# Rescheduling the attention-to-FFN seam: earlier layernorms, interleaved shared-expert work, second half of the shared down-projection placed after the routed experts

A Trainium2 kernel in raw Bass, reviewed for correctness before it was run.

## The reference

~~~python
import numpy as np
import jax
import jax.numpy as jnp
def _softmax(x, axis=-1):
    return jax.nn.softmax(x, axis=axis)
def _gelu(x):
    return jax.nn.gelu(x, approximate=True)
def _silu(x):
    return jax.nn.silu(x)
def _sigmoid(x):
    return jax.nn.sigmoid(x)
def _layernorm(x, axis=-1, eps=1e-05):
    m = jnp.mean(x, axis=axis, keepdims=True)
    v = jnp.var(x, axis=axis, keepdims=True)
    return (x - m) / jnp.sqrt(v + eps)
def _scatter_add(tgt, idx, src, axis=0):
    return tgt.at[idx].add(src)
def _segment_sum(src, seg, n):
    return jax.ops.segment_sum(src, seg, n)
kernel_name = 'mk_xattn_ffn_d1_seqx_r4_3b9cda'
def setup_inputs(seed: int=0):
    np.random.seed(seed)
    _w = jnp.asarray
    def _rec_inputs():
        import jax
        import jax.numpy as jnp
        _rk = jax.random.key(seed)
        x = -0.0002928 + 1 * jax.random.normal(jax.random.fold_in(_rk, 1), (8, 256, 512), jnp.float32)
        _lenS = 256 - jax.random.randint(jax.random.fold_in(_rk, 7), (8,), 0, max(1, 256 // 4) + 1, jnp.int32)
        _lenS2 = 256 - jax.random.randint(jax.random.fold_in(_rk, 8), (8,), 0, max(1, 256 // 4) + 1, jnp.int32)
        _ctx_2048P = jax.random.normal(jax.random.fold_in(_rk, 11), (8, 16, 512), jnp.float32)
        _ctx_2048c = jax.random.dirichlet(jax.random.fold_in(_rk, 511), 0.3 * jnp.ones((16,), jnp.float32), (8, 256))
        _ctx_2048t = jnp.einsum('bsk,bkd->bsd', _ctx_2048c, _ctx_2048P)
        _ctx_2048t = _ctx_2048t * jax.lax.rsqrt(jnp.mean(jnp.square(_ctx_2048t)) + 1e-12) * 0.953939
        ctx_2048 = -1.39393e-06 + 0.999914 * (_ctx_2048t + 0.3 * jax.random.normal(jax.random.fold_in(_rk, 611), (8, 256, 512), jnp.float32))
        _validS = jnp.arange(256)[None, :] < _lenS[:, None]
        _validS2 = jnp.arange(256)[None, :] < _lenS2[:, None]
        _causal = jnp.tril(jnp.ones((256, 256), dtype=bool))
        mask_Bx1x2048_fk1 = jnp.where(jnp.ones((8, 1, 512), dtype=bool), 1.0, 0.0).astype(jnp.float32)
        return (x, ctx_2048, mask_Bx1x2048_fk1)
    x, ctx_2048, mask_Bx1x2048_fk1 = _rec_inputs()
    def _L0_xattn_setup():
        import math
        import jax, jax.numpy as jnp
        import numpy as np
        SIZE = 256
        HEADS = 16
        HEAD_DIM = SIZE // HEADS
        B, T, S = (2, 512, 512)
        NEG = 1000000.0
        key = jax.random.key(seed)
        ks = jax.random.split(key, 10)
        target = jax.random.normal(ks[0], (B, SIZE, T), dtype=jnp.float32)
        source = jax.random.normal(ks[1], (B, SIZE, S), dtype=jnp.float32)
        target_mask = (jax.random.uniform(ks[2], (B, 1, T)) > 0.1).astype(jnp.float32)
        source_mask = (jax.random.uniform(ks[3], (B, 1, S)) > 0.1).astype(jnp.float32)
        scale = 1.0 / math.sqrt(SIZE)
        Wq = jax.random.normal(ks[4], (SIZE, SIZE), dtype=jnp.float32) * scale
        Wk = jax.random.normal(ks[5], (SIZE, SIZE), dtype=jnp.float32) * scale
        Wv = jax.random.normal(ks[6], (SIZE, SIZE), dtype=jnp.float32) * scale
        bq = jax.random.normal(ks[7], (SIZE,), dtype=jnp.float32) * 0.01
        bk = jax.random.normal(ks[8], (SIZE,), dtype=jnp.float32) * 0.01
        bv = jax.random.normal(ks[9], (SIZE,), dtype=jnp.float32) * 0.01
        return {'target': target, 'source': source, 'target_mask': target_mask, 'source_mask': source_mask, 'Wq': Wq, 'bq': bq, 'Wk': Wk, 'bk': bk, 'Wv': Wv, 'bv': bv}
    _L0_xattn_all = _L0_xattn_setup()
    _L0_xattn_in = {k: v for k, v in _L0_xattn_all.items() if k in ('Wq', 'bq', 'Wk', 'bk', 'Wv', 'bv')}
    del _L0_xattn_all
    def _L0_ffn_setup():
        import jax, jax.numpy as jnp
        import numpy as np
        B, S, H, I, E, NS, TOPK = (2, 256, 512, 352, 8, 1, 2)
        SCALE = 1.0
        key = jax.random.key(seed)
        ks = jax.random.split(key, 8)
        init = lambda k, shp: jax.random.normal(k, shp, dtype=jnp.float32) * 0.02
        return dict(x=jax.random.normal(ks[0], (B, S, H), dtype=jnp.float32), router_w=init(ks[1], (E, H)), shared_gate=init(ks[2], (I, H)), shared_up=init(ks[3], (I, H)), shared_down=init(ks[4], (H, I)), w_gate=init(ks[5], (E, I, H)), w_up=init(ks[6], (E, I, H)), w_down=init(ks[7], (E, H, I)))
    _L0_ffn_all = _L0_ffn_setup()
    _L0_ffn_in = {k: v for k, v in _L0_ffn_all.items() if k in ('router_w', 'shared_gate', 'shared_up', 'shared_down', 'w_gate', 'w_up', 'w_down')}
    del _L0_ffn_all
    return {'x': x, 'ctx_2048': ctx_2048, 'mask_Bx1x2048_fk1': mask_Bx1x2048_fk1, 'L0_xattn_Wq': _L0_xattn_in['Wq'], 'L0_xattn_bq': _L0_xattn_in['bq'], 'L0_xattn_Wk': _L0_xattn_in['Wk'], 'L0_xattn_bk': _L0_xattn_in['bk'], 'L0_xattn_Wv': _L0_xattn_in['Wv'], 'L0_xattn_bv': _L0_xattn_in['bv'], 'L0_ffn_router_w': _L0_ffn_in['router_w'], 'L0_ffn_shared_gate': _L0_ffn_in['shared_gate'], 'L0_ffn_shared_up': _L0_ffn_in['shared_up'], 'L0_ffn_shared_down': _L0_ffn_in['shared_down'], 'L0_ffn_w_gate': _L0_ffn_in['w_gate'], 'L0_ffn_w_up': _L0_ffn_in['w_up'], 'L0_ffn_w_down': _L0_ffn_in['w_down']}
def reference(x, ctx_2048, mask_Bx1x2048_fk1, L0_xattn_Wq, L0_xattn_bq, L0_xattn_Wk, L0_xattn_bk, L0_xattn_Wv, L0_xattn_bv, L0_ffn_router_w, L0_ffn_shared_gate, L0_ffn_shared_up, L0_ffn_shared_down, L0_ffn_w_gate, L0_ffn_w_up, L0_ffn_w_down):
    import jax
    import jax.numpy as jnp
    def _L0_xattn_ref(target, source, target_mask, source_mask, Wq, bq, Wk, bk, Wv, bv):
        import math
        import jax, jax.numpy as jnp
        import numpy as np
        SIZE = 256
        HEADS = 16
        HEAD_DIM = SIZE // HEADS
        B, T, S = (2, 512, 512)
        NEG = 1000000.0
        b, _, t = target.shape
        s = source.shape[-1]
        q = jnp.einsum('oc,bct->bot', Wq, target) + bq[None, :, None]
        k = jnp.einsum('oc,bcs->bos', Wk, source) + bk[None, :, None]
        v = jnp.einsum('oc,bcs->bos', Wv, source) + bv[None, :, None]
        q = q.reshape(b, HEADS, HEAD_DIM, t)
        k = k.reshape(b, HEADS, HEAD_DIM, s)
        v = v.reshape(b, HEADS, HEAD_DIM, s)
        dot = jnp.einsum('bhdt,bhds->bhts', q, k) / math.sqrt(HEAD_DIM)
        mask = target_mask[:, :, :, None] * source_mask[:, :, None, :]
        dot = mask * dot - (1.0 - mask) * NEG
        amap = jax.nn.softmax(dot, axis=-1) * mask
        out = jnp.einsum('bhts,bhds->bhdt', amap, v)
        return out.reshape(b, HEADS * HEAD_DIM, t)
    def _L0_ffn_ref(x, router_w, shared_gate, shared_up, shared_down, w_gate, w_up, w_down):
        import jax, jax.numpy as jnp
        import numpy as np
        B, S, H, I, E, NS, TOPK = (2, 256, 512, 352, 8, 1, 2)
        SCALE = 1.0
        Bs, Ss, Hs = x.shape
        flat = x.reshape(-1, Hs)
        N = flat.shape[0]
        g = flat @ shared_gate.T
        u = flat @ shared_up.T
        shared_out = jax.nn.sigmoid(g) * u @ shared_down.T
        logits = flat @ router_w.T
        weights = jax.nn.softmax(logits, axis=-1)
        top_w, top_idx = jax.lax.top_k(weights, TOPK)
        top_w = top_w * SCALE
        comb = jnp.zeros_like(weights).at[jnp.arange(N)[:, None], top_idx].add(top_w)
        xb = flat.astype(jnp.bfloat16)
        wg = w_gate.astype(jnp.bfloat16)
        wu = w_up.astype(jnp.bfloat16)
        wd = w_down.astype(jnp.bfloat16)
        ge = jnp.einsum('nh,eih->nei', xb, wg)
        ue = jnp.einsum('nh,eih->nei', xb, wu)
        he = jax.nn.sigmoid(ge) * ue
        de = jnp.einsum('nei,ehi->neh', he, wd)
        routed = (comb.astype(jnp.bfloat16)[:, :, None] * de).astype(jnp.float32).sum(axis=1)
        return x + shared_out.reshape(Bs, Ss, Hs) + routed.reshape(Bs, Ss, Hs)
    x = x + _L0_xattn_ref(_layernorm(x, axis=-1), ctx_2048, mask_Bx1x2048_fk1, mask_Bx1x2048_fk1, L0_xattn_Wq, L0_xattn_bq, L0_xattn_Wk, L0_xattn_bk, L0_xattn_Wv, L0_xattn_bv)
    x = x + _L0_ffn_ref(_layernorm(x, axis=-1), L0_ffn_router_w, L0_ffn_shared_gate, L0_ffn_shared_up, L0_ffn_shared_down, L0_ffn_w_gate, L0_ffn_w_up, L0_ffn_w_down)
    return x
_drawn_inputs = setup_inputs
def setup_inputs(seed=0):
    import zlib
    import numpy as np
    out = dict(_drawn_inputs(seed))
    spreads = {}
    factors = {'L0_xattn_bv': 7.111,
     'L0_ffn_router_w': 6.552,
     'L0_ffn_shared_gate': 24.332,
     'L0_ffn_w_gate': 8.0,
     'L0_ffn_w_up': 5.625,
     'L0_ffn_w_down': 5.622}
    for name, (base, spread) in spreads.items():
        noise = np.random.default_rng([zlib.crc32(name.encode()), seed]).standard_normal(out[name].shape)
        drawn = base * np.exp(spread * noise) if base else spread * noise
        out[name] = jnp.asarray(drawn.astype(out[name].dtype))
    for name, factor in factors.items():
        out[name] = (out[name] * factor).astype(out[name].dtype)
    return out
~~~

## The kernel before

This version passed the check below.

Parts that the change does not touch are left out, as marked.

~~~python
import concourse.bass as bass
from concourse import mybir
from contextlib import ExitStack
F32 = mybir.dt.float32
BF = mybir.dt.bfloat16
U32 = mybir.dt.uint32
I32 = mybir.dt.int32
ALU = mybir.AluOpType
ACT = mybir.ActivationFunctionType
AX = mybir.AxisListType
B = 8
T = 512
NU = 16
NG = 32
NE = 8
NTILE = 23
NX = 105
NK = 108
QP = (0, 0, 1, 1, 0, 2)
KP = (0, 1, 0, 1, 2, 0)
SP = (0, .4, 2.0, 2.8)
STP = (.8, 1.2, 1.6, 2.4)
AVP = 3.2
IW = (128, 128, 96)
class Queue:
    def __init__(self):
        self.items = []
    def at(self, when, emit):
        self.items.append((when, len(self.items), emit))
    def run(self, eng):
# ... lines 31 to 39 left out
def xattn_moe(nc, x, ctx, mask, maskc, wqkv, bqk, bv, sg, su, sd, wg, wu, wd, out):
    prt = nc.dram_tensor("scr_parts", (NU, 2, 128, 3, T), BF, kind="Internal").ap()
    auxq = nc.dram_tensor("scr_auxq", (B, 9, T), BF, kind="Internal").ap()
    auxk = nc.dram_tensor("scr_auxk", (B, 12, T), BF, kind="Internal").ap()
    sums = nc.dram_tensor("scr_sums", (NU, 8, T), F32, kind="Internal").ap()
    recs = nc.dram_tensor("scr_recs", (NU, 128, 32), F32, kind="Internal").ap()
    xs = nc.dram_tensor("scr_xs", (256 * NTILE, T), BF, kind="Internal").ap()
    ys = nc.dram_tensor("scr_ys", (256 * NTILE, T), BF, kind="Internal").ap()
    stack = ExitStack()
    with stack:
        def sb(name, shape, dt):
            return stack.enter_context(nc.sbuf_tensor(name, shape, dt))
        def sem(name):
            return stack.enter_context(nc.semaphore(name))
        X = sb("X", [128, 16, T], F32)
        ident = sb("ident", [128, 128], F32)
        identb = sb("identb", [128, 128], BF)
        SW = sb("SW", [128, 4384], F32)
# ... lines 58 to 61 left out
        BIG = sb("BIG", [128, 8, 4352], BF)
        big = BIG[:, :, :].rearrange("p e n -> p (e n)")
        QK = big[:, 0:24576].rearrange("p (a b c d) -> p a b c d", a=3, b=2, c=8)
        late = big[:, 24576:34816].bitcast(F32)
        VT = late[:, 0:4096].rearrange("p (a b c d) -> p a b c d", a=2, b=4, c=16)
        FB = late[:, 4096:5120].rearrange("p (a t) -> p a t", a=2)
        E = sb("E", [128, 4, 4, T], F32)
        CT = sb("CT", [128, 2, 2, T], F32)
        XN = sb("XN", [128, 2, 2, T], F32)
        WP = sb("WP", [128, 3072], F32)
        WQ = WP[:, 0:1536].rearrange("p (a b c) -> p a b c", a=3, b=2)
        PT = WP[:, 1536:3072].bitcast(BF).rearrange("p (a b c) -> p a b c", a=2, b=3)
        ML = sb("ML", [128, 2, 4, T], F32)
        MB, U, A = ML[:, 0, 0:2, :], ML[:, 0, 2:4, :], ML[:, 1, 0:2, :]
# ... lines 76 to 79 left out
        TM = sb("TM", [128, B, 32], F32)
        zero = sb("zero", [128, 1], F32)
        mhalf = sb("mhalf", [128, 4], F32)
        MX = sb("MX", [128, 2, 16], F32)
        NR = sb("NR", [128, 16], F32)
        NMP = sb("NMP", [128, 2, 4, 12], BF)
        NT = sb("NT", [12, T], BF)
        SM = sb("SM", [128, 32], F32)
        RC = sb("RC", [128, 32], F32)
        ST6 = sb("ST6", [128, 4, 6], F32)
        MV = sb("MV", [128, 4, 2], F32)
        VE = sb("VE", [128, 4], F32)
        R0 = sb("R0", [128, 4], F32)
        RT = sb("RT", [128, 4], F32)
        RR = sb("RR", [128, 2, 4], F32)
        NMR = sb("NMR", [128, 2, 4], F32)
        iotai = sb("iotai", [128, NTILE], I32)
        iotaf = sb("iotaf", [128, NTILE], F32)
        rev8 = sb("rev8", [128, 8], F32)
        M8 = sb("M8", [128, 16, 2], F32)
        SL = sb("SL", [128, 2, 16], U32)
        ET = sb("ET", [128, NTILE], I32)
        PS = stack.enter_context(nc.psum_tensor("PS", [128, 8, T], F32))
        AVB, MIS = 6, 7
        misb = PS[0:12, MIS, :].bitcast(BF)
        qkf = QK[:, :, :, :, :].rearrange("p a b c d -> p (a b c d)")
        ef = E[:, :, :, :].rearrange("p a b c -> p (a b c)")
        MK = ef[:, 1536:1568]
        Z = ef[:, 1568:1664].rearrange("p (k t) -> p k t", k=3)
        ZP = ef[:, 1664:1808].bitcast(BF).rearrange("p (r k t) -> p r k t", r=3, k=3)
        yT = [E[:, b, :, :] for b in range(4)]
        TH = WP[:, 2048:3072].rearrange("p (a n) -> p a n", a=2)
        Y = [CT[:, :, :, :].rearrange("p a b n -> p (a b) n"), XN[:, :, :, :].rearrange("p a b n -> p (a b) n")]
        YBF = [YB0[:, 0:4, :], YB0[:, 4:8, :]] + [ML[:, 0, 2 * i:2 * i + 2, :].rearrange("p a t -> p (a t)").bitcast(BF)
                                                  .rearrange("p (a t) -> p a t", a=4) for i in range(2)]
        HS = WP[:, 0:2048].rearrange("p (r a n) -> p r a n", r=2, a=2)
        HS2 = ML[:, 1, :, :]
        at = [0]
        def table(shape, dt=F32, rows=128):
            n = 1
            for k in shape:
                n *= k
            v = late[0:rows, at[0]:at[0] + n]
            at[0] += n
            if dt is not F32:
                v = v.bitcast(dt)
            return v if len(shape) == 1 else v.rearrange("p (a b) -> p a b", a=shape[0])
        LG = table([T], rows=8)
        LT, LE = table([4, 8]), table([4, 8])
        LM, LS = table([4]), table([4])
        EQ = table([4, 8])
        OH = [table([16, 8]), table([16, 8])]
        MM, PF, TT, S0, S1, PO = (table([16, 8]) for _ in range(6))
        NI = table([8], I32)
        TC, I0, I1, BX = (table([8]) for _ in range(4))
        SF = table([16])
        CM = table([NTILE, 8])
        EF = table([NTILE])
# ... lines 138 to 141 left out
        XS = [cf[:, 1024 * i:1024 * i + 1024].rearrange("p (a n) -> p a n", a=2) for i in range(2)]
        XT = [cf[:, 2048 + 1024 * i:3072 + 1024 * i].rearrange("p (k n) -> p k n", k=4) for i in range(2)]
        YS = [xf[:, 1024 * i:1024 * i + 1024].rearrange("p (a n) -> p a n", a=2) for i in range(2)]
        HE = [xf[:, 2048 + 768 * i:2816 + 768 * i].rearrange("p (k n) -> p k n", k=3) for i in range(2)]
        GB = E[:, 0, 0:4, :].rearrange("p a t -> p (a t)").bitcast(BF).rearrange("p (a t) -> p a t", a=8)
        def qb(u):
            return (u % 3 - 1) % 3
        s = {n: sem(n) for n in (
            "we", "fill", "fz", "tr", "M", "rt", "sc", "yb", "xt", "xte", "g2", "th2", "h2", "d2", "de2", "ga",
            "w1", "w2", "tm", "fr0", "fr1", "pt0", "pt1",
            "w", "sw", "msk", "ax", "axw", "id", "vt1", "cst", "S", "mx", "nm", "nmt", "nmc", "ST", "ex", "av",
            "ave", "mm", "me", "qk", "vv", "vs", "fr", "pt", "sr", "rc", "rw", "rb", "a", "lnA", "lnP", "lnB", "xn",
# ... lines 154 to 233 left out
        def pool_setup(e):
# ... lines 235 to 242 left out
            e.affine_select(out=identb[:, :], in_=identb[:, :], compare_op=ALU.not_equal, fill=1.0, base=0,
                            pattern=[[-1, 128]], channel_multiplier=1).then_inc(s["id"], 1)
            e.iota(iotai[:, :], [[1, NTILE]], base=0, channel_multiplier=0).then_inc(s["id"], 1)
            e.wait_ge(s["id"], 5)
            e.tensor_copy(iotaf[:, :], iotai[:, :]).then_inc(s["id"], 1)
# ... lines 248 to 266 left out
        def norm(n, tA, tP, tB, tN):
# ... lines 268 to 295 left out
                dch.step(e, e.tensor_tensor(rr, r, t, ALU.mult))
                e.scalar_tensor_tensor(NMR[:, n % 2, 0:k], MV[:, 0:k, 0], -1.0, rr, ALU.mult, ALU.mult)\
                    .then_inc(s["lnB"], 1)
            def normalise(e):
                e.wait_ge(s["lnB"], n + 1)
                if n < 8:
                    if n >= 2:
                        e.wait_ge(s["mm"], mi["q", 2 * n - 3] + 1)
                    dst = XN[:, n % 2, :, :]
                else:
                    if n >= 10:
                        e.wait_ge(s["gu"], tuse[n - 10] + 1)
                        e.wait_ge(s["ba"], n - 9)
                        e.wait_ge(s["yb"], n - 9)
                    else:
                        e.wait_ge(s["mm"], len(uses))
                    dst = Y[n % 2]
                for i in range(k):
                    ins = e.activation(dst[:, i, :], X[:, x0 + i, :], ACT.Identity,
                                       bias=NMR[:, n % 2, i:i + 1], scale=RR[:, n % 2, i:i + 1])
                ins.then_inc(s["xn"], 1)
            dve.at(tA, stage_a)
            pool.at(tP, stage_p)
            dve.at(tB, stage_b)
            act.at(tN, normalise)
        def project_qk(w, i):
            b, o = w // 2, w % 2
            name = ("qk"[i], w)
            t0 = mt[name]
            def mm(kt):
                def emit(e):
                    if kt == 0:
                        e.wait_ge(s["me"], mi[name])
                        if i == 0:
                            e.wait_ge(s["xn"], b + 1)
                        else:
                            e.wait_ge(s_ct[b % 2], 16 * (b // 2 + 1))
                        if w == 0:
                            e.wait_ge(s["w1"], 16) if i else e.wait_ge(s["w"], 32)
                    src = XN[:, b % 2, kt, :] if i == 0 else CT[:, b % 2, kt, :]
                    ins = e.matmul(PS[:, MIS, :], WQ[:, i, kt, 128 * o:128 * o + 128], src,
                                   start=(kt == 0), stop=(kt == 1))
                    if kt == 1:
                        ins.then_inc(s["mm"], 1)
                return emit
            pe.at(t0, mm(0))
            pe.at(t0 + 4 / 32, mm(1))
            def evac(e):
                e.wait_ge(s["mm"], mi[name] + 1)
                if w:
                    e.wait_ge(s["fr%d" % i], w)
                if w == 0 and i == 0:
                    e.wait_ge(s["w"], 32)
                    e.activation(bqkc[:, 0:2], bqkc[:, 0:2], ACT.Copy, scale=0.25).then_inc(s["c1"], 1)
# ... lines 350 to 357 left out
            def split(e):
                chain = dch if early else pch
                e.wait_ge(s["me"], mi[name] + 1)
                e.wait_ge(s_mb[b % 2], 16 * (b // 2 + 1))
                if w == 0:
# ... lines 363 to 366 left out
                if not early and 2 * w + i > 1:
                    if i:
                        e.wait_ge(s["pt0"], w + 1) if w >= 2 else e.wait_ge(s["pt1"], w)
                    else:
                        e.wait_ge(s["pt1"], w)
                e.tensor_tensor(t1, FB[:, i, :], MB[:, b % 2, :], ALU.mult).then_inc(fr, 1)
                e.wait_ge(fr, w + 1)
# ... lines 374 to 383 left out
        def load_unit(w):
            b = w // 2
            def emit(e):
# ... lines 387 to 393 left out
                for i, parts in ((0, QP), (1, KP)):
                    dst = QK[:, qb(w), i, :, :]
                    src = prt[w, i].rearrange("(h d) r t -> r d h t", d=16)
                    for j in range(6):
                        e.dma_start(dst[16 * j:16 * j + 16], src[parts[j]]).then_inc(done, 16)
                e.dma_start(QK[96:105, qb(w), 0, :, :],
                            auxq[b].rearrange("r (o t) -> r o t", o=1).broadcast_to([9, 8, T])).then_inc(done, 16)
# ... lines 401 to 403 left out
        def project_v(w):
# ... lines 405 to 407 left out
            def mm(j):
                def emit(e):
                    if j == 0:
                        e.wait_ge(s["me"], mi[name])
                        e.wait_ge(s_ct[b % 2], 16 * (b // 2 + 1))
                        if w == 0:
# ... lines 414 to 423 left out
            def evac(e):
                e.wait_ge(s["mm"], mi[name] + 1)
                if w == 0:
                    e.wait_ge(s["cst"], 32)
# ... lines 428 to 438 left out
            def scale(e):
                e.wait_ge(s["vv"], w + 1)
                e.wait_ge(s["me"], mi[name] + 1)
                for j in range(2):
                    st = 2 * half + j
# ... lines 444 to 448 left out
        def load_ctx(b):
            def emit(e):
                e.wait_ge(s["mm"], mi["v", 2 * b - 3] + 1)
                load_source(e, b)
                e.wait_ge(s["fr0"], 2 * b - 2)
                e.wait_ge(s["fr1"], 2 * b - 2)
                load_mask(e, b)
            sp.at(mt["v", 2 * b - 3] + 4 / 32, emit)
        def scores_max(g):
            u, h0 = g // 2, 4 * (g % 2)
            t0 = g / 2 - 1
            for n in range(16):
                hh, tt = n // 4, n % 4
                N = 16 * g + n
# ... lines 463 to 475 left out
            def split(e):
# ... lines 477 to 481 left out
                if g >= 2:
                    e.wait_ge(s["mm"], mi["n", g - 2] + 1)
                p = NMP[:, g % 2, :, :]
                r = NR[:, :].rearrange("p (t h) -> p t h", t=4)
# ... lines 486 to 491 left out
            def turn(e):
                e.wait_ge(s["me"], mi["n", g])
                e.wait_ge(s["nm"], g + 1)
                if g == 0:
# ... lines 496 to 500 left out
            def evac(e):
                e.wait_ge(s["mm"], mi["n", g] + 1)
                if g:
                    e.wait_ge(s_nl[(g - 1) % 2], 16 * ((g - 1) // 2 + 1))
                e.activation(NT[:, :], misb[:, 0:T], ACT.Copy).then_inc(s["me"], 1)
                e.wait_ge(s["me"], mi["n", g] + 1)
                e.wait_ge(s_ld[u % 3], 14 * 16 * (u // 3 + 1))
                e.dma_start(QK[NX:NK, qb(u), 0, h0:h0 + 4, :], NT[:, :]).then_inc(s_nl[g % 2], 16)
# ... lines 509 to 570 left out
        def finish_unit(u):
# ... lines 572 to 580 left out
            def recip(e):
# ... lines 582 to 587 left out
                e.tensor_tensor(RC[:, :], RC[:, :], TM[:, b, :], ALU.mult).then_inc(s["rc"], 1)
            dve.at(t0 + 14.9 / 32, recip)
            def spread(e):
                e.wait_ge(s["rc"], u + 1)
# ... lines 592 to 595 left out
                e.dma_start(RB[:, :], recs[u].rearrange("(h o c) t -> h o (c t)", o=1, c=16)
                            .broadcast_to([8, 16, T])).then_inc(s["rb"], 16)
            sp.at(t0 + 16.5 / 32, spread)
            def add(e):
                e.wait_ge(s["rb"], 16 * (u + 1))
# ... lines 601 to 604 left out
                e.tensor_tensor(X[:, u, :], X[:, u, :], RB[:, :], ALU.add).then_inc(s["a"], 1)
            pool.at(t0 + 24 / 32, add)
        norm(0, -12, -12, -11, -11)
        norm(1, -1.5, -1.45, -1.4, -1.35)
        for b in range(2, B):
            norm(b, 2 * b - 5 + .70, 2 * b - 5 + .75, 2 * b - 4 + .31, 2 * b - 4 + .40)
        for w in range(NU):
            project_qk(w, 0)
            project_qk(w, 1)
            project_v(w)
            load_unit(w)
        for b in range(2, B):
            load_ctx(b)
        for g in range(NG):
            scores_max(g)
            attend(g)
        for u in range(NU):
            finish_unit(u)
        seq = []
        for blk in range(4):
            seq += [("T", blk, 0), ("T", blk, 1)]
            if blk:
                seq.append(("R", blk - 1))
            seq.append(("G", blk, 2))
        seq += [("G", 0, 0), ("R", 3), ("G", 0, 1), ("C",)]
        for blk in range(4):
            nxt = [("G", blk + 1, 0), ("G", blk + 1, 1)] if blk < 3 else []
            for nt in range(4):
                if nt in (0, 2) and nxt:
                    seq.append(nxt.pop(0))
                seq.append(("D", blk, nt))
        guq = [q for q in seq if q[0] in "TG"]
        gi = {q: i for i, q in enumerate(guq)}
        tq = {q: i for i, q in enumerate([q for q in guq if q[0] == "T"])}
        hq = {q: i for i, q in enumerate([q for q in guq if q[0] == "G"])}
        dq = {q: i for i, q in enumerate([q for q in seq if q[0] in "RDC"])}
        tuse = {blk: gi["T", blk, 1] for blk in range(4)}
        base, dt_ = 17.0, 1 / 32
        def when(item):
            return base + seq.index(item) * dt_
        def wait_pair(e, q):
            i = gi[q] - 2
            if i >= 0:
                p = guq[i]
                if p[0] == "T":
                    e.wait_ge(s["te"], tq[p] + 1)
                else:
                    e.wait_ge(s["h"], hq[p] + 1)
        def bc(ap, n=4):
            return ap.rearrange("p (a o) -> p a o", o=1).broadcast_to([128, n, 8])
        def turn_block(blk, j):
            item = ("T", blk, j)
            pair = 2 * (gi[item] % 2)
            def mm(e):
                if blk == 0 and j == 0:
                    e.wait_ge(s["mx"], 16 * NG)
                    e.wait_ge(s["ex"], 8 * NG)
                    e.wait_ge(s["ave"], NG)
                    e.wait_ge(s["me"], len(uses))
                wait_pair(e, item)
                e.wait_ge(s["xn"], 8 + blk + 1)
                for k in (2 * j, 2 * j + 1):
                    for nt in range(4):
                        ins = e.transpose(PS[:, pair + k % 2, 128 * nt:128 * nt + 128],
                                          Y[blk % 2][:, nt, 128 * k:128 * k + 128], ident[:, :])
                ins.then_inc(s["gu"], 1)
            pe.at(when(item), mm)
            def evac(e):
                e.wait_ge(s["gu"], gi[item] + 1)
                if blk == 0 and j == 0:
                    e.wait_ge(s["av"], 4 * NG)
                e.activation(yT[blk][:, 2 * j:2 * j + 2, :], PS[:, pair:pair + 2, :], ACT.Copy).then_inc(s["te"], 1)
            act.at(when(item) + .5 * dt_, evac)
        def shared_gate_up(blk, it):
            item = ("G", blk, it)
            pair = 2 * (gi[item] % 2)
            w = IW[it]
            def mm(e):
                wait_pair(e, item)
                e.wait_ge(s["te"], 2 * (blk + 1))
                if blk == 0:
                    e.wait_ge(s["sw"], 48)
                wide = w + 8 if it == 2 else w
                for k in range(4):
                    e.matmul(PS[0:wide, pair, :], sgw[:, k, 128 * it:128 * it + wide], yT[blk][:, k, :],
                             start=(k == 0), stop=(k == 3))
                for k in range(4):
                    ins = e.matmul(PS[0:w, pair + 1, :], suw[:, k, 128 * it:128 * it + w], yT[blk][:, k, :],
                                   start=(k == 0), stop=(k == 3))
                ins.then_inc(s["gu"], 1)
            pe.at(when(item), mm)
            def tanh(e):
                e.wait_ge(s["gu"], gi[item] + 1)
                if it == 2:
                    if blk:
                        e.wait_ge(s["dn"], dq["R", blk - 1] + 1)
                    else:
                        e.wait_ge(s["av"], 4 * NG)
                    e.activation(LG, PS[96:104, pair, :], ACT.Copy).then_inc(s["lg"], 1)
                if hq[item] >= 2:
                    e.wait_ge(s["h"], hq[item] - 1)
                else:
                    e.wait_ge(s_pw[0], 16 * NU)
                    e.wait_ge(s_pw[1], 16 * NU)
                e.activation(TH[0:w, hq[item] % 2, :], PS[0:w, pair, :], ACT.Tanh, scale=0.5).then_inc(s["th"], 1)
            act.at(when(item) + .5 * dt_, tanh)
            def hidden(e):
                e.wait_ge(s["th"], hq[item] + 1)
                if it == 2:
                    e.wait_ge(s["lg"], blk + 1)
                    e.wait_ge(s["a"], NU)
                    dst = HS2[0:w, blk, :]
                else:
                    if blk >= 2:
                        e.wait_ge(s["dn"], dq["D", blk - 2, 3] + 1)
                    else:
                        e.wait_ge(s["mm"], len(uses))
                        e.wait_ge(s_pw[0], 16 * NU)
                    dst = HS[0:w, blk % 2, it, :]
                e.scalar_tensor_tensor(dst, TH[0:w, hq[item] % 2, :], 1.0, PS[0:w, pair + 1, :],
                                       ALU.add, ALU.mult).then_inc(s["h"], 1)
            dve.at(when(item) + .7 * dt_, hidden)
        def router(blk):
            item = ("R", blk)
            r = dq[item]
            bank = 4 + r % 4
            t = slice(4 * blk, 4 * blk + 4)
            def mm(e):
                e.wait_ge(s["lg"], blk + 1)
                if r >= 4:
                    e.wait_ge(s["de"], r - 3)
                for nt in range(4):
                    ins = e.transpose(PS[:, bank, 8 * nt:8 * nt + 8], LG[:, 128 * nt:128 * nt + 128],
                                      ident[0:8, 0:8])
                ins.then_inc(s["dn"], 1)
            pe.at(when(item), mm)
            def top2(e):
                e.wait_ge(s["dn"], r + 1)
                e.wait_ge(s["de"], r)
                e.wait_ge(s["av"], 4 * NG)
                e.tensor_copy(LT, PS[:, bank, 0:32].rearrange("p (a b) -> p a b", a=4)).then_inc(s["de"], 1)
                e.wait_ge(s["de"], r + 1)
                dch.step(e, e.tensor_reduce(LM, LT, AX.X, ALU.max))
                e.tensor_tensor(LE, LT, bc(LM), ALU.subtract).then_inc(s["le"], 1)
# ... lines 749 to 766 left out
        def route():
# ... lines 768 to 773 left out
            def mm(e):
                e.wait_ge(s["M"], 1)
                e.wait_ge(s["tr"], 4)
                if r >= 4:
                    e.wait_ge(s["de"], r - 3)
                m = MM.rearrange("p a b -> p (a b)")
                e.matmul(PS[:, bank, 0:128], tri, m, start=True, stop=True)
                e.matmul(PS[:, bank, 128:256], ones, m, start=True, stop=True).then_inc(s["dn"], 1)
            pe.at(when(item), mm)
            def slots(e):
                st = dch.step
                e.wait_ge(s["dn"], r + 1)
                e.wait_ge(s["de"], r)
                e.tensor_copy(PF, PS[:, bank, 0:128].rearrange("p (a b) -> p a b", a=16))
                e.tensor_copy(TT, PS[:, bank, 128:256].rearrange("p (a b) -> p a b", a=16)).then_inc(s["de"], 1)
                e.wait_ge(s["de"], r + 1)
                def running(src, a, b, n):
                    d = 1
# ... lines 792 to 809 left out
                for i in range(2):
                    st(e, e.tensor_tensor(OH[i], OH[i], PO, ALU.mult))
                    st(e, e.tensor_reduce(SF, OH[i], AX.X, ALU.add))
                    st(e, e.tensor_copy(SL[:, i, :], SF))
                st(e, e.tensor_tensor(CM, bc(iotaf[:, :], NTILE),
                                      inc.rearrange("p (o a) -> p o a", o=1).broadcast_to([128, NTILE, 8]),
                                      ALU.is_ge))
                st(e, e.tensor_reduce(EF, CM, AX.X, ALU.add))
                e.tensor_scalar(ET[:, :], EF, 7.0, None, ALU.min).then_inc(s["rt"], 1)
            dve.at(when(item) + .7 * dt_, slots)
            def scatter(e):
                e.wait_ge(s["rt"], 1)
# ... lines 822 to 827 left out
                for i in range(5, 8):
                    load_expert(i)(e)
            pool.at(when(item) + .8 * dt_, scatter)
        def constants(e):
            e.wait_ge(s["av"], 4 * NG)
            e.memset(tri, 1.0).then_inc(s["tr"], 1)
            e.memset(ones, 1.0).then_inc(s["tr"], 1)
            e.wait_ge(s["tr"], 2)
            e.affine_select(out=tri, in_=tri, compare_op=ALU.is_gt, fill=0.0, base=0,
                            pattern=[[1, 128]], channel_multiplier=-1).then_inc(s["tr"], 2)
        pool.at(base - .01, constants)
        def shared_down(blk, nt):
            item = ("D", blk, nt)
            r = dq[item]
            bank = 4 + r % 4
            def mm(e):
                if nt == 0:
                    e.wait_ge(s["h"], hq["G", blk, 1] + 1)
                if r >= 4:
                    e.wait_ge(s["de"], r - 3)
                n = slice(128 * nt, 128 * nt + 128)
                for it in range(3):
                    h = HS2[0:96, blk, n] if it == 2 else HS[:, blk % 2, it, n]
                    ins = e.matmul(PS[:, bank, :], h, sdw[0:IW[it], it, :], start=(it == 0), stop=(it == 2))
                ins.then_inc(s["dn"], 1)
            pe.at(when(item), mm)
            def evac(e):
                e.wait_ge(s["dn"], r + 1)
                e.wait_ge(s["ba"], blk + 1)
                acc = X[:, 4 * blk + nt, :]
                e.scalar_tensor_tensor(acc, PS[:, bank, :], 0.5, acc, ALU.mult, ALU.add).then_inc(s["de"], 1)
            dve.at(when(item) + .7 * dt_, evac)
        def add_base(blk):
            def f(e):
                e.wait_ge(s["xn"], 8 + blk + 1)
                for nt in range(4):
                    ins = e.tensor_tensor(X[:, 4 * blk + nt, :], X[:, 4 * blk + nt, :], Y[blk % 2][:, nt, :], ALU.add)
                ins.then_inc(s["ba"], 1)
            return f
        def narrow(blk):
            def f(e):
                e.wait_ge(s["xn"], 8 + blk + 1)
                if blk >= 2:
                    e.wait_ge(s["ave"], NG)
                    e.wait_ge(s_u[0], 80 * NU)
                    e.wait_ge(s_u[1], 80 * NU)
                e.activation(YBF[blk], Y[blk % 2], ACT.Copy).then_inc(s["yb"], 1)
            return f
        for q in seq:
            if q[0] == "T":
                turn_block(q[1], q[2])
            elif q[0] == "G":
                shared_gate_up(q[1], q[2])
            elif q[0] == "R":
                router(q[1])
            elif q[0] == "D":
                shared_down(q[1], q[2])
            else:
                route()
        norm(8, 15.70, 15.72, 15.75, 15.80)
        norm(9, 15.90, 15.92, 16.05, 16.06)
        act.at(15.82, narrow(0))
        act.at(16.08, narrow(1))
        pool.at(15.85, add_base(0))
        pool.at(16.07, add_base(1))
        for n in (2, 3):
            t0 = when(("T", n - 2, 1))
            norm(8 + n, t0 + .1 * dt_, t0 + .1 * dt_, t0 + .3 * dt_, t0 + .6 * dt_)
            act.at(t0 + .65 * dt_, narrow(n))
            pool.at(t0 + .7 * dt_, add_base(n))
        def early_expert(i):
            def f(e):
                e.wait_ge(s["ST"], 16 * (14 if i == 0 else 15 if i <= 2 else 16))
                load_expert(i)(e)
            return f
        pool.at(15.3, early_expert(0))
        for i in range(1, 5):
            pool.at(16.08 + i / 1000, early_expert(i))
        tb = base + len(seq) * dt_ + 1
        expert, regs = {}, []
        def load_slots(j):
            def f(e):
                if j == 0:
                    e.wait_ge(s["sc"], 16 * 32)
                    e.wait_ge(s["ba"], 3)
                    e.wait_ge(s["yb"], 3)
                    e.wait_ge(s["gu"], tuse[2] + 1)
                if j >= 2:
                    e.wait_ge(s["xt"], j - 1)
                e.dma_start(XS[j % 2], xs[256 * j:256 * j + 256].rearrange("(a p) t -> p a t", p=128))\
                    .then_inc(s_xs[j % 2], 16)
            sp.at(tb + j - 1.5, f)
        def turn_slots(j):
            bank = PS[:, 6 + j % 2, :].bitcast(BF)
            def mm(e):
                e.wait_ge(s_xs[j % 2], 16 * (j // 2 + 1))
                if j == 0:
                    e.wait_ge(s["de"], len(dq))
                    e.wait_ge(s["id"], 4)
                if j >= 2:
                    e.wait_ge(s["xte"], j - 1)
                for k in range(4):
                    for a in range(2):
                        ins = e.transpose(bank[:, 256 * k + 128 * a:256 * k + 128 * a + 128],
                                          XS[j % 2][:, a, 128 * k:128 * k + 128], identb[:, :])
                ins.then_inc(s["xt"], 1)
            pe.at(tb + j - .35, mm)
            def evac(e):
                e.wait_ge(s["xt"], j + 1)
                if j >= 2:
                    e.wait_ge(s["g2"], 3 * (j - 1))
                e.activation(XT[j % 2], bank.rearrange("p (k n) -> p k n", k=4), ACT.Copy).then_inc(s["xte"], 1)
            act.at(tb + j - .25, evac)
        def gate_up(j, it):
            q = 3 * j + it
            bank, w = q % 4, IW[it]
            def mm(e):
                if q == 0:
                    e.wait_ge(s["h"], len(hq))
                    e.wait_ge(s["we"], 16 * 3 * NE)
                    e.wait_ge(s["rt"], 1)
                if q >= 4:
                    e.wait_ge(s["h2"], q - 3)
                if it == 0:
                    e.wait_ge(s["xte"], j + 1)
                    if j % 8 == 0:
                        n = min(8, NTILE - j)
                        if not regs:
                            regs.extend(e.alloc_register(f"expert{i}") for i in range(8))
                        e.reg_load(regs[0:n], ET[0:1, j:j + n])
                    expert[j] = e.snap(regs[j % 8], min_val=0, max_val=7)
                for c in range(2):
                    for k in range(4):
                        o = 1408 * c + 352 * k + 128 * it
                        ins = e.matmul(PS[0:w, bank, 256 * c:256 * c + 256],
                                       BIG[:, bass.ds(expert[j], 1), o:o + w].rearrange("p a b -> p (a b)"),
# ... lines 964 to 966 left out
            def tanh(e):
# ... lines 968 to 970 left out
                elif q == 0:
                    e.wait_ge(s["h"], len(hq))
                e.activation(TH4[0:w, q % 4, :], PS[0:w, bank, 0:256], ACT.Tanh, scale=0.5).then_inc(s["th2"], 1)
            act.at(tb + j + it / 3 + .2, tanh)
# ... lines 975 to 985 left out
        def down(j, a):
            r = 2 * j + a
            bank = 4 + r % 2
            def mm(e):
                e.wait_ge(s["h2"], 3 * (j + 1))
                if r >= 2:
                    e.wait_ge(s["de2"], r - 1)
                for it in range(3):
                    w = IW[it]
                    o = 2816 + 512 * it
                    ins = e.matmul(PS[:, bank, :], HE[j % 2][0:w, it, 128 * a:128 * a + 128],
                                   BIG[0:w, bass.ds(expert[j], 1), o:o + 512].rearrange("p a b -> p (a b)"),
                                   start=(it == 0), stop=(it == 2))
                ins.then_inc(s["d2"], 1)
            pe.at(tb + j + 1 + (.1 if a == 0 else .43), mm)
            def evac(e):
                e.wait_ge(s["d2"], r + 1)
                if j >= 2 and a == 0:
                    e.wait_ge(s_ys[j % 2], 16 * (j // 2))
                e.tensor_scalar(YS[j % 2][:, a, :], PS[:, bank, :], 0.5, None, ALU.mult).then_inc(s["de2"], 1)
            dve.at(tb + j + 1 + (.35 if a == 0 else .68), evac)
            if a == 1:
                def store(e):
                    e.wait_ge(s["de2"], r + 1)
                    e.dma_start(ys[256 * j:256 * j + 256].rearrange("(a p) t -> p a t", p=128), YS[j % 2])\
                        .then_inc(s_ys[j % 2], 16)
                sp.at(tb + j + 1.8, store)
        TH4 = WP[:, 2048:3072].rearrange("p (a n) -> p a n", a=4)
        for j in range(NTILE):
            load_slots(j)
            turn_slots(j)
            for it in range(3):
                gate_up(j, it)
            for a in range(2):
                down(j, a)
        te = tb + NTILE + 3
        def gather(i, c):
            n = 2 * i + c
            def f(e):
                if n == 0:
                    e.wait_ge(s_ys[0], 16 * ((NTILE + 1) // 2))
                    e.wait_ge(s_ys[1], 16 * (NTILE // 2))
                    e.wait_ge(s["de"], len(dq))
                if n >= 8:
                    e.wait_ge(s["ga"], n - 7)
                e.indirect_dma_start(GB[:, n % 8, :], None, ys,
                                     bass.IndirectOffsetOnAxis(ap=SL[:, c, i:i + 1], axis=0)).then_inc(s_g[n % 8], 16)
            pool.at(te + n, f)
            def add(e):
                e.wait_ge(s_g[n % 8], 16 * (n // 8 + 1))
                if c:
                    e.wait_ge(s["ga"], n)
                e.scalar_tensor_tensor(X[:, i, :], GB[:, n % 8, :], M8[:, i, c:c + 1], X[:, i, :],
                                       ALU.mult, ALU.add).then_inc(s["ga"], 1)
            dve.at(te + n + .5, add)
            if c:
                def store(e):
                    e.wait_ge(s["ga"], n + 1)
                    e.dma_start(out[i // 2, 128 * (i % 2):128 * (i % 2) + 128, :], X[:, i, :]).then_inc(s["out"], 16)
                sp.at(te + n + .7, store)
        for i in range(16):
            for c in range(2):
                gather(i, c)
        sp.at(1000, lambda e: e.wait_ge(s["out"], 16 * 16))
        block = stack.enter_context(nc.Block())
        @block.sync
# ... lines 1052 to 1057 left out
        def _(eng):
            act.run(eng)
        @block.vector
        def _(eng):
            dve.run(eng)
        @block.gpsimd
        def _(eng):
            pool.run(eng)
def kernel(**inputs):
    import numpy as np
# ... lines 1068 to 1096 left out
    args = {n: nc.dram_tensor(f"in_{n}", v.shape, mybir.dt.from_np(v.dtype), kind="ExternalInput").ap()
            for n, v in arrays.items()}
    out = nc.dram_tensor("out_0", (8, 256, 512), F32, kind="ExternalOutput").ap()
# ... lines 1100 to 1103 left out
~~~

## The change

The change shortens the stretch between the last attention units and the routed experts. The second layernorm's blocks 0 and 1 start while attention still runs, each waiting, for its buffer, only for the last projection that reads it. The transposes, gate/up products and routers are interleaved more tightly, and the hidden slots are permuted so that block 0 needs only the split temporaries to be free. The shared down-projections of blocks 2 and 3 are taken off the critical path and put in a `last` list, timed after the routed experts and under the gathers. Bank waits, the `ndq` count and a wait per X tile replace the old wait on all of `dq`.

~~~diff
--- before.py
+++ after.py
@@ -113,8 +113,9 @@
         YBF = [YB0[:, 0:4, :], YB0[:, 4:8, :]] + [ML[:, 0, 2 * i:2 * i + 2, :].rearrange("p a t -> p (a t)").bitcast(BF)
                                                   .rearrange("p (a t) -> p a t", a=4) for i in range(2)]
         HS = WP[:, 0:2048].rearrange("p (r a n) -> p r a n", r=2, a=2)
         HS2 = ML[:, 1, :, :]
+        H2 = (3, 0, 1, 2)
         at = [0]
         def table(shape, dt=F32, rows=128):
             n = 1
             for k in shape:
@@ -307,9 +308,9 @@
                         e.wait_ge(s["gu"], tuse[n - 10] + 1)
                         e.wait_ge(s["ba"], n - 9)
                         e.wait_ge(s["yb"], n - 9)
                     else:
-                        e.wait_ge(s["mm"], len(uses))
+                        e.wait_ge(s["mm"], mi["v" if n == 8 else "q", 15] + 1)
                     dst = Y[n % 2]
                 for i in range(k):
                     ins = e.activation(dst[:, i, :], X[:, x0 + i, :], ACT.Identity,
                                        bias=NMR[:, n % 2, i:i + 1], scale=RR[:, n % 2, i:i + 1])
@@ -619,29 +620,26 @@
             scores_max(g)
             attend(g)
         for u in range(NU):
             finish_unit(u)
-        seq = []
-        for blk in range(4):
-            seq += [("T", blk, 0), ("T", blk, 1)]
-            if blk:
-                seq.append(("R", blk - 1))
-            seq.append(("G", blk, 2))
-        seq += [("G", 0, 0), ("R", 3), ("G", 0, 1), ("C",)]
-        for blk in range(4):
-            nxt = [("G", blk + 1, 0), ("G", blk + 1, 1)] if blk < 3 else []
-            for nt in range(4):
-                if nt in (0, 2) and nxt:
-                    seq.append(nxt.pop(0))
-                seq.append(("D", blk, nt))
+        seq = [("T", 0, 0), ("T", 0, 1), ("T", 1, 0), ("G", 0, 2), ("T", 1, 1), ("G", 0, 0), ("T", 2, 0), ("R", 0),
+               ("G", 1, 2), ("T", 2, 1), ("T", 3, 0), ("R", 1), ("G", 2, 2), ("T", 3, 1), ("R", 2), ("G", 3, 2),
+               ("G", 0, 1), ("R", 3), ("G", 1, 0), ("C",), ("G", 1, 1)]
+        seq += [("D", 0, nt) for nt in range(4)] + [("G", 2, 0), ("G", 2, 1)]
+        seq += [("D", 1, nt) for nt in range(4)] + [("G", 3, 0), ("G", 3, 1)]
+        last = [("D", blk, nt) for blk in (2, 3) for nt in range(4)]
         guq = [q for q in seq if q[0] in "TG"]
         gi = {q: i for i, q in enumerate(guq)}
         tq = {q: i for i, q in enumerate([q for q in guq if q[0] == "T"])}
         hq = {q: i for i, q in enumerate([q for q in guq if q[0] == "G"])}
-        dq = {q: i for i, q in enumerate([q for q in seq if q[0] in "RDC"])}
+        dq = {q: i for i, q in enumerate([q for q in seq + last if q[0] in "RDC"])}
+        ndq = len(dq) - len(last)
         tuse = {blk: gi["T", blk, 1] for blk in range(4)}
         base, dt_ = 17.0, 1 / 32
+        tb = base + len(seq) * dt_ + 1
         def when(item):
+            if item in last:
+                return tb + NTILE + 2.1 + last.index(item) * 2.5
             return base + seq.index(item) * dt_
         def wait_pair(e, q):
             i = gi[q] - 2
             if i >= 0:
@@ -711,10 +709,14 @@
             def hidden(e):
                 e.wait_ge(s["th"], hq[item] + 1)
                 if it == 2:
                     e.wait_ge(s["lg"], blk + 1)
-                    e.wait_ge(s["a"], NU)
-                    dst = HS2[0:w, blk, :]
+                    if blk == 0:
+                        e.wait_ge(s["pt0"], NU)
+                        e.wait_ge(s["pt1"], NU)
+                    else:
+                        e.wait_ge(s["a"], NU - 1 if blk == 1 else NU)
+                    dst = HS2[0:w, H2[blk], :]
                 else:
                     if blk >= 2:
                         e.wait_ge(s["dn"], dq["D", blk - 2, 3] + 1)
                     else:
@@ -842,13 +844,17 @@
             bank = 4 + r % 4
             def mm(e):
                 if nt == 0:
                     e.wait_ge(s["h"], hq["G", blk, 1] + 1)
+                    e.wait_ge(s["h"], hq["G", blk, 0] + 1)
+                if item == last[0]:
+                    e.wait_ge(s["de2"], 2 * NTILE)
+                    e.wait_ge(s["xte"], NTILE)
                 if r >= 4:
                     e.wait_ge(s["de"], r - 3)
                 n = slice(128 * nt, 128 * nt + 128)
                 for it in range(3):
-                    h = HS2[0:96, blk, n] if it == 2 else HS[:, blk % 2, it, n]
+                    h = HS2[0:96, H2[blk], n] if it == 2 else HS[:, blk % 2, it, n]
                     ins = e.matmul(PS[:, bank, :], h, sdw[0:IW[it], it, :], start=(it == 0), stop=(it == 2))
                 ins.then_inc(s["dn"], 1)
             pe.at(when(item), mm)
             def evac(e):
@@ -866,9 +872,12 @@
             return f
         def narrow(blk):
             def f(e):
                 e.wait_ge(s["xn"], 8 + blk + 1)
-                if blk >= 2:
+                if blk == 2:
+                    e.wait_ge(s["fr0"], NU)
+                    e.wait_ge(s["fr1"], NU)
+                if blk == 3:
                     e.wait_ge(s["ave"], NG)
                     e.wait_ge(s_u[0], 80 * NU)
                     e.wait_ge(s_u[1], 80 * NU)
                 e.activation(YBF[blk], Y[blk % 2], ACT.Copy).then_inc(s["yb"], 1)
@@ -883,28 +892,25 @@
             elif q[0] == "D":
                 shared_down(q[1], q[2])
             else:
                 route()
-        norm(8, 15.70, 15.72, 15.75, 15.80)
-        norm(9, 15.90, 15.92, 16.05, 16.06)
-        act.at(15.82, narrow(0))
-        act.at(16.08, narrow(1))
-        pool.at(15.85, add_base(0))
-        pool.at(16.07, add_base(1))
-        for n in (2, 3):
-            t0 = when(("T", n - 2, 1))
-            norm(8 + n, t0 + .1 * dt_, t0 + .1 * dt_, t0 + .3 * dt_, t0 + .6 * dt_)
-            act.at(t0 + .65 * dt_, narrow(n))
-            pool.at(t0 + .7 * dt_, add_base(n))
+        norm(8, 14.02, 14.05, 14.30, 14.35)
+        norm(9, 14.40, 14.42, 14.65, 14.70)
+        t0 = when(("T", 0, 1))
+        norm(10, 14.80, 14.85, 15.10, t0 + .6 * dt_)
+        norm(11, t0 + .4 * dt_, t0 + .4 * dt_, t0 + 1.3 * dt_, when(("T", 1, 1)) + .6 * dt_)
+        for n in range(4):
+            t0 = when(("T", n, 1)) - (1.5 * dt_ if n >= 2 else 0)
+            act.at(t0 + .55 * dt_, narrow(n))
+            pool.at(t0 + .1 * dt_, add_base(n))
         def early_expert(i):
             def f(e):
                 e.wait_ge(s["ST"], 16 * (14 if i == 0 else 15 if i <= 2 else 16))
                 load_expert(i)(e)
             return f
         pool.at(15.3, early_expert(0))
         for i in range(1, 5):
             pool.at(16.08 + i / 1000, early_expert(i))
-        tb = base + len(seq) * dt_ + 1
         expert, regs = {}, []
         def load_slots(j):
             def f(e):
                 if j == 0:
@@ -921,9 +927,9 @@
             bank = PS[:, 6 + j % 2, :].bitcast(BF)
             def mm(e):
                 e.wait_ge(s_xs[j % 2], 16 * (j // 2 + 1))
                 if j == 0:
-                    e.wait_ge(s["de"], len(dq))
+                    e.wait_ge(s["de"], ndq)
                     e.wait_ge(s["id"], 4)
                 if j >= 2:
                     e.wait_ge(s["xte"], j - 1)
                 for k in range(4):
@@ -1017,23 +1023,25 @@
             for it in range(3):
                 gate_up(j, it)
             for a in range(2):
                 down(j, a)
-        te = tb + NTILE + 3
+        te = tb + NTILE + 3.0
         def gather(i, c):
             n = 2 * i + c
             def f(e):
                 if n == 0:
                     e.wait_ge(s_ys[0], 16 * ((NTILE + 1) // 2))
                     e.wait_ge(s_ys[1], 16 * (NTILE // 2))
-                    e.wait_ge(s["de"], len(dq))
+                    e.wait_ge(s["h"], len(hq))
                 if n >= 8:
                     e.wait_ge(s["ga"], n - 7)
                 e.indirect_dma_start(GB[:, n % 8, :], None, ys,
                                      bass.IndirectOffsetOnAxis(ap=SL[:, c, i:i + 1], axis=0)).then_inc(s_g[n % 8], 16)
             pool.at(te + n, f)
             def add(e):
                 e.wait_ge(s_g[n % 8], 16 * (n // 8 + 1))
+                if c == 0:
+                    e.wait_ge(s["de"], dq["D", i // 4, i % 4] + 1)
                 if c:
                     e.wait_ge(s["ga"], n)
                 e.scalar_tensor_tensor(X[:, i, :], GB[:, n % 8, :], M8[:, i, c:c + 1], X[:, i, :],
                                        ALU.mult, ALU.add).then_inc(s["ga"], 1)
~~~

## The check

The check is the build for the chip, then a run in the instruction-level simulator with its race detector on. The run must end, and the outputs must be finite and agree with the reference within bounds. The ways it can end:

A. it passes
B. a data race: two accesses to the same memory (SBUF, PSUM or DRAM) that nothing orders, a PSUM bank conflict among them
C. a semaphore race: a wait that different increments can meet, or an increment or clear that is not ordered with a wait and can change what the wait sees
D. deadlock or hang: instructions wait on each other for ever, whether the build finds the cycle, the simulator stops, or the run times out
E. NaN or inf turns up in an output or on the way
F. wrong values: finite, but they differ from the reference by more than the check allows
G. a read of memory that was never written or still holds another tile's data, or an access out of bounds
H. the build refuses the kernel: no space, an operand or instruction that the hardware rules do not allow, or a check of the builder such as low-precision accumulation
I. the chip stops the program with an error

## The review, before the run

**Down-projection, semaphore `de` (least trusted).** `seq` now holds 33 items, with only `("D", 0, nt)` and `("D", 1, nt)` among them. The eight items for blocks 2 and 3 live in `last`.

`dq` numbers `seq + last`: R0–R3 are 0–3, C is 4, D0 is 5–8, D1 is 9–12, D2 is 13–16 and D3 is 17–20. So `len(dq)` is 21 and `ndq` is 13. `when()` has a branch for `last`, and `shared_down` has an `item == last[0]` branch.

Something must call `shared_down` for those eight items. The only caller is the dispatch loop, and its header `for q in seq:` falls between two hunks unchanged. The hunk offsets agree (old 866 to new 872, old 883 to new 892), so no edited line hides there. No hunk adds a loop over `last` or appends it to `seq`. D2 and D3 therefore put nothing on the PE or DVE queue.

Increments of `de`: four routers, one route and eight evacuations make 13. Waits on it:
- `turn_slots(0)` wants `ndq` = 13, which is met, so the routed experts run.
- The gather add with `c == 0` wants `dq["D", i // 4, i % 4] + 1`. For i = 0..7 that is 6..13, which is met.
- For i = 8 it is 14, and `de` never passes 13.

VectorE stops at n = 16 with `ga` at 16. GpSimd issues gathers through n = 23 and then waits for `ga >= 17`. Sync has stored tiles 0–7 and waits for `ga >= 18`, so `out` stays at 128 and the final wait for 256 cannot be met. The run hangs. Without that wait, tiles 8–15 would lack the shared expert's output.

**Checked and found safe**
- Y[0]/CT and Y[1]/XN: normalise 8 waits for `mi["v", 15]` and normalise 9 for `mi["q", 15]`. These are the same last readers that `load_ctx` and the earlier norms rely on.
- Y reuse: normalise 10 and 11 wait for `gu` 2 and 5 plus `ba` and `yb`. The producers are at 1.0/1.1/1.55 and 4.0/4.1/4.55 steps, ahead of 1.6 and 4.6.
- Norm 11 statistics at 1.4 steps: GpSimd's stage follows VectorE's. The last attention add has to precede 17.04; its start time is not shown, but u + 1 would put it at 16.75.
- `te`: transposes keep block order, so `2 * (blk + 1)` still counts correctly.
- PSUM pairs 0–3: `wait_pair` uses the new `gi`, and `te` or `h` of the user two back releases the pair.
- Banks 4–7 before the experts: `de >= r - 3`, then `ndq`, cover every D item actually emitted.
- LG: each R(blk-1) precedes G(blk, 2) on TensorE, and the copy waits for its `dn`.
- HS: G20/G21 wait for `dn >= 9` and G30/G31 for `dn >= 13`. Both producers come earlier in `seq`.
- HS2 permutation: slots 0 and 1 alias A, so `a` at 15 and 16 fits unit parity. Slot 3 depends on unseen aliases, and the `pt0`/`pt1` waits suggest the split temporary.
- `narrow(2)` over MB: `fr0`/`fr1` at 16 is the release `load_mask` already uses. `narrow(3)` keeps its waits for U.
- GB over yT[0]: `h >= 12` means every gate/up product has been consumed.
- XN during the experts: D3's `ba >= 4` no longer precedes HE writes. The HE writer's own waits are not shown; `tuse[3]` suggests they exist.
- Numerics and dtypes are unchanged.

A race in an unseen alias could be reported before the hang, but no line shown supports one.

Chances: A 2%, B 5%, C 1%, D 87%, E 0.5%, F 2.5%, G 1%, H 0.5%, I 0.5%.

Forecast: D.

## The result

The version deadlocked.

~~~text
DeadlockException: Deadlock detected!
simulate(): machine quiescent with 6 timeline(s) still parked — deadlock:
  core 0 I-13046: parked on SemWait { wait: SyncWait { sync_type: semaphore, id: 165, ant_name: Some("de"), wait_mode: sem_ge_imm, wait_value: Some(14), wait_reg: None }, receive_overhead_ns: 7 }
  core 0 I-13048: parked on DeviceAcquire { device: Engine { engine: DVE, component: WAIT_STAGE }, role: OTHER, parts: DeviceParts { mask: 65535, mode: 0 } }
  core 0 I-13986: parked on SemWait { wait: SyncWait { sync_type: semaphore, id: 115, ant_name: Some("ga"), wait_mode: sem_ge_imm, wait_value: Some(17), wait_reg: None }, receive_overhead_ns: 8 }
  core 0 I-14022: parked on SemWait { wait: SyncWait { sync_type: semaphore, id: 97, ant_name: Some("barrier_Pool_Activation_PE_DVE_SP_release"), wait_mode: sem_ge_imm, wait_value: Some(1), wait_reg: None }, receive_overhead_ns: 4 }
  core 0 I-14024: parked on SemWait { wait: SyncWait { sync_type: semaphore, id: 97, ant_name: Some("barrier_Pool_Activation_PE_DVE_SP_release"), wait_mode: sem_ge_imm, wait_value: Some(1), wait_reg: None }, receive_overhead_ns: 12 }
  core 0 I-927: parked on SemWait { wait: SyncWait { sync_type: semaphore, id: 115, ant_name: Some("ga"), wait_mode: sem_ge_imm, wait_value: Some(18), wait_reg: None }, receive_overhead_ns: 0 }
  Core 0: DVE is stuck at I-13046 (TensorScalarPtr, kernel.py:1046): de (Sem165) is 13 and must be >= 14. Everything found on this core that adds to it has run; DVE I-12714 (TensorScalarPtr, kernel.py:864) is the last in program order.
  Core 0: PL is stuck at I-13986 (RegisterMove, just before kernel.py:1037): ga (Sem115) is 16 and must be >= 17. DVE I-13046 (TensorScalarPtr, kernel.py:1046) would add 1, but DVE is stuck at it; 15 more instructions would add to it.
  Core 0: SP is stuck at I-927 (DMACopy, kernel.py:1052): ga (Sem115) is 16 and must be >= 18. DVE I-13046 (TensorScalarPtr, kernel.py:1046) would add 1, but DVE is stuck at it; 15 more instructions would add to it.
  Core 0: PE is stuck at I-14024 (EventSemaphore, just after kernel.py:1002): barrier_Pool_Activation_PE_DVE_SP_release (Sem97) is 0 and must be >= 1. PL I-14031 (EventSemaphore) would add 4, but comes 19 instructions after I-13986, where PL is stuck.
  Core 0: ACT is stuck at I-14022 (EventSemaphore, just after kernel.py:979): barrier_Pool_Activation_PE_DVE_SP_release (Sem97) is 0 and must be >= 1. PL I-14031 (EventSemaphore) would add 4, but comes 19 instructions after I-13986, where PL is stuck.
~~~

## The repair

A later version passed the same check. Against the failing version:

~~~diff
--- before.py
+++ after.py
@@ -876,19 +876,19 @@
                 if blk == 2:
                     e.wait_ge(s["fr0"], NU)
                     e.wait_ge(s["fr1"], NU)
                 if blk == 3:
                     e.wait_ge(s["ave"], NG)
                     e.wait_ge(s_u[0], 80 * NU)
                     e.wait_ge(s_u[1], 80 * NU)
                 e.activation(YBF[blk], Y[blk % 2], ACT.Copy).then_inc(s["yb"], 1)
             return f
-        for q in seq:
+        for q in seq + last:
             if q[0] == "T":
                 turn_block(q[1], q[2])
             elif q[0] == "G":
                 shared_gate_up(q[1], q[2])
             elif q[0] == "R":
                 router(q[1])
             elif q[0] == "D":
                 shared_down(q[1], q[2])
             else:
~~~

## Why

**The fault.** The change takes the shared down-projections of blocks 2 and 3 out of `seq` and puts them in `last`: `last = [("D", blk, nt) for blk in (2, 3) for nt in range(4)]`. The numbering covers both lists: `dq = {q: i for i, q in enumerate([q for q in seq + last if q[0] in "RDC"])}`. `when()` has a branch for `last`, and `shared_down` tests `item == last[0]`. The loop that emits the work was left as `for q in seq:`, so `shared_down` is never called for those eight items. They put no matmul on TensorE and no evacuation on VectorE.

**The count of `de`.** `seq` holds four R items (numbers 0–3), C (4), D0 (5–8) and D1 (9–12). Each adds one to `de`, which makes 13. The last is the evacuation of `("D", 1, 3)`. The tool agrees: `de (Sem165) is 13 and must be >= 14`, everything that adds to it has run, and the last adder is at `kernel.py:864`, a `TensorScalarPtr` on DVE.

**Order of events.**
- `turn_slots(0)` waits for `ndq`, which is 21 − 8 = 13, so the routed experts run to their end.
- The gather adds with `c == 0` wait for `dq["D", i // 4, i % 4] + 1`. For i = 0..7 that is 6..13, which is met.
- For i = 8 the wait is 14. That add is n = 16. `ga` stands at 16 because n = 0..15 are done, and 16 + 1 + 15 remaining make the 32 adds.
- Pool waits for `ga >= 17`, which is `n - 7` at n = 24. Sync waits for 18, which is `n + 1` for the store at n = 17.
- TensorE and ScalarE have reached the closing barrier, whose release comes after Pool's stuck point.

The waiter on `de` stands at `te + n + .5` in VectorE's queue. Its holder would be an evacuation timed at `tb + NTILE + 2.1` and later, ahead of it, but that instruction does not exist. There is no cycle: VectorE waits for a missing producer, and the other engines wait, directly or through Pool, for VectorE.

**The repair.** Its one changed line, `for q in seq + last:`, emits the eight items, so `de` reaches 21. The times place each before its user: D2's first evacuation falls near tb + NTILE + 2.1 and the i = 8 add at + 19.5; D3's last falls near + 19.6 and the i = 15, c = 0 add at + 33.5. TensorE reaches the first of them at + 2.1, after its last routed down-projection at + 0.43. Its waits `e.wait_ge(s["de2"], 2 * NTILE)` and `e.wait_ge(s["xte"], NTILE)` are met by earlier work.

This is a cure. The missing arithmetic now runs, and the later version passed the value comparison too. Every other line of the diff is context. Deleting the `de` wait would at best have let the run end, with tiles 8–15 lacking the shared expert's output (not run).

The rest of the reschedule needed no alteration to pass. The evidence does not show how far from the reference the outputs would have been without the wait.

## On a chip

Yes, a chip would hang as well: no instruction in the program would raise `de` from 13 to 14, so VectorE's wait can never be met. This rests on the code; the Trainium skill's page "Debugging Trainium Hangs" lists unsatisfiable semaphore waits among the usual causes of a kernel-level hang.

## The review in hindsight

The review was right in letter and in mechanism. The step that decided it was asking who calls `shared_down` for the items in `last`: "The only caller is the dispatch loop, and its header `for q in seq:` falls between two hunks unchanged." It then used the hunk offsets to rule out a hidden edit.

Counting `de` to 13 against the wait of 14 at i = 8 gave the values that the tool printed: `de` 13 against 14, `ga` 16 against 17 on Pool and 18 on Sync.

It stopped at VectorE, Pool and Sync. TensorE and ScalarE also appear in the report, but only at the final barrier, so nothing was lost. The places it left open, among them the start time of the last attention add, the unseen aliases of HS2 slot 3 and the XN reuse during the experts, raised no complaint in the version that passed.

## What to carry to other kernels

When a schedule list is split in two, find every loop that walks the old list and check that the numbering, the timing and the emitting loop all cover the same items. An item that has a number and a time but is never emitted still raises the wait values that depend on it. For each new wait, count the increments that are actually emitted, up to the largest value any trip asks for; here the first 16 adds passed and i = 8 was the first to ask for more than the 13 emitted.
